# Deferring the softmax-denominator reciprocals and range limits of each head pair into the next pair's steps

A Trainium2 kernel in raw Bass, reviewed for correctness before it was run.

## The reference

~~~python
import numpy as np
import jax
import jax.numpy as jnp
def _softmax(x, axis=-1):
    return jax.nn.softmax(x, axis=axis)
def _gelu(x):
    return jax.nn.gelu(x, approximate=True)
def _silu(x):
    return jax.nn.silu(x)
def _sigmoid(x):
    return jax.nn.sigmoid(x)
def _layernorm(x, axis=-1, eps=1e-05):
    m = jnp.mean(x, axis=axis, keepdims=True)
    v = jnp.var(x, axis=axis, keepdims=True)
    return (x - m) / jnp.sqrt(v + eps)
def _scatter_add(tgt, idx, src, axis=0):
    return tgt.at[idx].add(src)
def _segment_sum(src, seg, n):
    return jax.ops.segment_sum(src, seg, n)
kernel_name = 'mk_xattn_seq_d1_seqx_r8_5d478d'
def setup_inputs(seed: int=0):
    np.random.seed(seed)
    _w = jnp.asarray
    def _rec_inputs():
        import jax
        import jax.numpy as jnp
        _rk = jax.random.key(seed)
        x = -0.0002928 + 1 * jax.random.normal(jax.random.fold_in(_rk, 1), (1, 1024, 128), jnp.float32)
        _lenS = 1024 - jax.random.randint(jax.random.fold_in(_rk, 7), (1,), 0, max(1, 1024 // 4) + 1, jnp.int32)
        _lenS2 = 6404 - jax.random.randint(jax.random.fold_in(_rk, 8), (1,), 0, max(1, 6404 // 4) + 1, jnp.int32)
        _ctx_1024P = jax.random.normal(jax.random.fold_in(_rk, 11), (1, 16, 128), jnp.float32)
        _ctx_1024c = jax.random.dirichlet(jax.random.fold_in(_rk, 511), 0.3 * jnp.ones((16,), jnp.float32), (1, 6404))
        _ctx_1024t = jnp.einsum('bsk,bkd->bsd', _ctx_1024c, _ctx_1024P)
        _ctx_1024t = _ctx_1024t * jax.lax.rsqrt(jnp.mean(jnp.square(_ctx_1024t)) + 1e-12) * 0.953939
        ctx_1024 = -1.39393e-06 + 0.999914 * (_ctx_1024t + 0.3 * jax.random.normal(jax.random.fold_in(_rk, 611), (1, 6404, 128), jnp.float32))
        return (x, ctx_1024)
    x, ctx_1024 = _rec_inputs()
    def _L0_xattn_setup():
        import jax, jax.numpy as jnp
        import numpy as np
        N_HEADS, D_MODEL, D_K, D_V = (16, 128, 64, 64)
        B, S = (2, 256)
        key = jax.random.key(seed)
        k = jax.random.split(key, 7)
        s = 1.0 / np.sqrt(D_MODEL)
        return {'input_Q': jax.random.normal(k[0], (B, S, D_MODEL), jnp.float32), 'input_K': jax.random.normal(k[1], (B, S, D_MODEL), jnp.float32), 'input_V': jax.random.normal(k[2], (B, S, D_MODEL), jnp.float32), 'W_Q': jax.random.normal(k[3], (D_MODEL, N_HEADS * D_K), jnp.float32) * s, 'W_K': jax.random.normal(k[4], (D_MODEL, N_HEADS * D_K), jnp.float32) * s, 'W_V': jax.random.normal(k[5], (D_MODEL, N_HEADS * D_V), jnp.float32) * s, 'W_O': jax.random.normal(k[6], (N_HEADS * D_V, D_MODEL), jnp.float32) * s}
    _L0_xattn_all = _L0_xattn_setup()
    _L0_xattn_in = {k: v for k, v in _L0_xattn_all.items() if k in ('W_Q', 'W_K', 'W_V', 'W_O')}
    del _L0_xattn_all
    return {'x': x, 'ctx_1024': ctx_1024, 'L0_xattn_W_Q': _L0_xattn_in['W_Q'], 'L0_xattn_W_K': _L0_xattn_in['W_K'], 'L0_xattn_W_V': _L0_xattn_in['W_V'], 'L0_xattn_W_O': _L0_xattn_in['W_O']}
def reference(x, ctx_1024, L0_xattn_W_Q, L0_xattn_W_K, L0_xattn_W_V, L0_xattn_W_O):
    import jax
    import jax.numpy as jnp
    def _L0_xattn_ref(input_Q, input_K, input_V, W_Q, W_K, W_V, W_O):
        import jax, jax.numpy as jnp
        import numpy as np
        N_HEADS, D_MODEL, D_K, D_V = (16, 128, 64, 64)
        B, S = (2, 256)
        b = input_Q.shape[0]
        Q = (input_Q @ W_Q).reshape(b, -1, N_HEADS, D_K).transpose(0, 2, 1, 3)
        K = (input_K @ W_K).reshape(b, -1, N_HEADS, D_K).transpose(0, 2, 1, 3)
        V = (input_V @ W_V).reshape(b, -1, N_HEADS, D_V).transpose(0, 2, 1, 3)
        scores = jnp.einsum('bhqd,bhkd->bhqk', Q, K) / np.sqrt(D_K)
        attn = jax.nn.softmax(scores, axis=-1)
        context = jnp.einsum('bhqk,bhkd->bhqd', attn, V)
        context = context.transpose(0, 2, 1, 3).reshape(b, -1, N_HEADS * D_V)
        out = context @ W_O + input_Q
        mu = jnp.mean(out, axis=-1, keepdims=True)
        var = jnp.var(out, axis=-1, keepdims=True)
        return (out - mu) / jnp.sqrt(var + 1e-05)
    x = _L0_xattn_ref(x, ctx_1024, ctx_1024, L0_xattn_W_Q, L0_xattn_W_K, L0_xattn_W_V, L0_xattn_W_O)
    return x
_drawn_inputs = setup_inputs
def setup_inputs(seed=0):
    import zlib
    import numpy as np
    out = dict(_drawn_inputs(seed))
    spreads = {}
    factors = {}
    for name, (base, spread) in spreads.items():
        noise = np.random.default_rng([zlib.crc32(name.encode()), seed]).standard_normal(out[name].shape)
        drawn = base * np.exp(spread * noise) if base else spread * noise
        out[name] = jnp.asarray(drawn.astype(out[name].dtype))
    for name, factor in factors.items():
        out[name] = (out[name] * factor).astype(out[name].dtype)
    return out
~~~

## The kernel before

This version passed the check below.

~~~python
import concourse.bass as bass
from concourse import mybir
from contextlib import ExitStack
F32 = mybir.dt.float32
F32R = mybir.dt.float32r
I32 = mybir.dt.int32
ALU = mybir.AluOpType
ACT = mybir.ActivationFunctionType
AX = mybir.AxisListType
def cross_attention_kernel(nc: bass.Bass, xT: bass.AP, x: bass.AP, ctxT: bass.AP, w_q: bass.AP,
                           w_k: bass.AP, w_v: bass.AP, w_o: bass.AP, out: bass.AP):
    D, NQ = xT.shape
    NK = ctxT.shape[1]
    HD = w_q.shape[1]
    DH = 64
    PAIRS = HD // (2 * DH)
    SCALE = float(DH) ** -0.5
    P = 128
    QH = 512
    NQH = NQ // QH
    QT = NQ // P
    CHUNKS = -(-NK // P)
    LAST_KEYS = NK - (CHUNKS - 1) * P
    BLOCK = 4
    BK = BLOCK * P
    FULL_BLOCKS = NK // BK
    TAIL_KEYS = NK - FULL_BLOCKS * BK
    TAIL_COLS = (CHUNKS - FULL_BLOCKS * BLOCK) * P
    RING = 3
    TAIL_SLOT = RING
    RING_COLS = RING * BK + TAIL_COLS
    LOOP_STEPS = RING * BLOCK
    LOOPS = FULL_BLOCKS // RING - 1
    FIRST_STRAIGHT = 1 + LOOPS * LOOP_STEPS
    assert CHUNKS % RING == 0 and FULL_BLOCKS % RING == 0 and PAIRS % 2 == 0
    EPS = 1e-5
    SUM_MOST, SUM_LEAST = 1e20, 1e-20
    Q_STEPS = [FIRST_STRAIGHT, FIRST_STRAIGHT + 1, FIRST_STRAIGHT + 2, FIRST_STRAIGHT + 4]
    K_NEXT_STEP = 4 * FULL_BLOCKS
    def slot_of(b):
        return TAIL_SLOT if b == FULL_BLOCKS else b % RING
    def straight_uses(last):
        uses = []
        for c in range(CHUNKS):
            if c % BLOCK == 0 and c // BLOCK < FULL_BLOCKS:
                uses.append((c, ("k", c // BLOCK + 1)))
            if not last and c in Q_STEPS:
                uses.append((c, ("q", Q_STEPS.index(c))))
            if not last and c == K_NEXT_STEP:
                uses.append((c, ("k", 0)))
        return uses
    PRO_USES = 5
    PAIR_USES = len(straight_uses(False))
    NEXT_STEP_USE = {last: {c: (n, w) for n, (c, w) in enumerate(straight_uses(last))} for last in (False, True)}
    ctx = ExitStack()
    with ctx:
        def sb(name, shape, dt=F32):
            return ctx.enter_context(nc.sbuf_tensor(name, shape, dt))
        def pb(name, shape):
            return ctx.enter_context(nc.psum_tensor(name, shape, F32))
        def sem(name):
            return ctx.enter_context(nc.semaphore(name))
        xT_sb = sb("xT_sb", [P, NQ])
        x_sb = sb("x_sb", [P, QT, D])
        wo_sb = sb("wo_sb", [P, PAIRS, D])
        wq_dup = sb("wq_dup", [P, 2, 2, 2, DH])
        wk_sb = sb("wk_sb", [P, 2, 2 * DH])
        wv_sb = sb("wv_sb", [P, 2, 2 * DH])
        ctx_ring = sb("ctx_ring", [P, RING_COLS])
        k_parts = sb("k_parts", [P, 2, RING_COLS], F32R)
        q_parts = sb("q_parts", [P, 2, 2, 2, NQ], F32R)
        probs = sb("probs", [P, max(RING * 2 * NQ, CHUNKS * P)])
        v_ring = sb("v_ring", [P, RING, 2 * DH])
        sums = sb("sums", [P, 2, 2, NQ])
        o_raw = sb("o_raw", [P, NQ])
        inv_sum = sb("inv_sum", [P, NQ])
        limits = sb("limits", [P, 2, PAIRS * NQH])
        attn = sb("attn", [P, PAIRS, NQ])
        y = sb("y", [P, QT, D])
        stats = sb("stats", [P, QT, 6])
        mean_var = sb("mean_var", [P, QT, 2])
        inv_var = sb("inv_var", [P, QT])
        rstd = sb("rstd", [P, QT])
        ones = sb("ones", [P, DH])
        extremes = sb("extremes", [P, 2])
        in_range = sb("in_range", [P, 2])
        exact = sb("exact", [P, 1])
        use_general = sb("use_general", [1, 1], I32)
        g_row = probs[:, 0:CHUNKS * P]
        g_w = sb("g_w", [P, 3, 2 * DH])
        g_q = sb("g_q", [P, P])
        g_k = sb("g_k", [P, BK])
        g_v = sb("g_v", [P, 2 * DH])
        g_p = sb("g_p", [P, P])
        g_pT = sb("g_pT", [P, P])
        g_acc = sb("g_acc", [P, P])
        g_max = sb("g_max", [P, 1])
        g_bias = sb("g_bias", [P, 1])
        g_sum = sb("g_sum", [P, 1])
        g_inv = sb("g_inv", [P, 1])
        identity = sb("identity", [P, P])
        p_view = probs[:, 0:RING * 2 * NQ].rearrange("p (s h q) -> p s h q", s=RING, h=2)
        s_ps = pb("s_ps", [P, 2, NQ])
        o_ps = pb("o_ps", [P, NQ])
        kq_ps = pb("kq_ps", [P, QH])
        v_ps = pb("v_ps", [P, QH])
        den_ps = [kq_ps, v_ps]
        x_loaded = sem("x_loaded")
        xres_loaded = sem("xres_loaded")
        w_loaded = [sem(f"w_loaded{i}") for i in range(2)]
        ctx_loaded = [sem(f"ctx_loaded{i}") for i in range(RING + 1)]
        consts_ready = sem("consts_ready")
        kq_proj_done = sem("kq_proj_done")
        kq_high_ready = sem("kq_high_ready")
        kq_split = sem("kq_split")
        v_proj_done = sem("v_proj_done")
        v_ready = sem("v_ready")
        scores_ready = sem("scores_ready")
        probs_ready = sem("probs_ready")
        sums_done = sem("sums_done")
        pv_done = sem("pv_done")
        o_raw_ready = sem("o_raw_ready")
        den_done = sem("den_done")
        inv_ready = sem("inv_ready")
        limits_done = sem("limits_done")
        norm_done = sem("norm_done")
        y_done = sem("y_done")
        add_done = sem("add_done")
        ln_step = sem("ln_step")
        inv_var_ready = sem("inv_var_ready")
        rstd_ready = sem("rstd_ready")
        ln_done = sem("ln_done")
        stored = sem("stored")
        identity_ready = sem("identity_ready")
        range_step = sem("range_step")
        exact_ready = sem("exact_ready")
        exact_counted = sem("exact_counted")
        choice_ready = sem("choice_ready")
        g_w_loaded = sem("g_w_loaded")
        g_ctx_loaded = sem("g_ctx_loaded")
        g_q_done = sem("g_q_done")
        g_q_ready = sem("g_q_ready")
        g_k_done = sem("g_k_done")
        g_k_ready = sem("g_k_ready")
        g_s_done = sem("g_s_done")
        g_taken = sem("g_taken")
        g_row_step = sem("g_row_step")
        g_exp_done = sem("g_exp_done")
        g_p_ready = sem("g_p_ready")
        g_vp_done = sem("g_vp_done")
        g_vp_ready = sem("g_vp_ready")
        g_pv_done = sem("g_pv_done")
        g_attn_done = sem("g_attn_done")
        PV_CREDIT, SUM_CREDIT = RING, 2 * RING
        def use(pair, n):
            return PRO_USES + PAIR_USES * pair + n + 1
        def k_use(b, last):
            return [n for n, (_, w) in enumerate(straight_uses(last)) if w == ("k", b)][0]
        def run_pairs(eng, body):
            body(0, 0, True, False)
            with eng.Fori(0, PAIRS // 2 - 1) as i:
                for parity in (1, 0):
                    body(2 * i + (1 if parity else 2), parity, False, False)
            body(PAIRS - 1, 1, False, True)
        def run_steps(eng, step):
            step(0, 0, False)
            with eng.Fori(0, LOOPS) as j:
                for k in range(1, 1 + LOOP_STEPS):
                    step(LOOP_STEPS * j + k, k, True)
            for c in range(FIRST_STRAIGHT, CHUNKS):
                step(c, c, False)
        def cols_of(k, looped):
            b = k // BLOCK
            s = b % RING if looped else slot_of(b)
            return s * BK + (k % BLOCK) * P
        G_CHUNKS_TAIL = CHUNKS - FULL_BLOCKS * BLOCK
        G_BLOCKS = FULL_BLOCKS + 1
        G_TAKES = G_BLOCKS + CHUNKS
        def g_loops(eng, per_pair, per_tile, per_head):
            with eng.Fori(0, PAIRS) as pair:
                per_pair(pair)
                with eng.Fori(0, QT) as t:
                    per_tile(pair, t)
                    for head in range(2):
                        per_head(pair, t, head, 2 * QT * pair + 2 * t + head)
        def g_blocks(eng, body):
            with eng.Fori(0, FULL_BLOCKS) as b:
                body(b, 0)
            body(FULL_BLOCKS, TAIL_SLOT)
        def g_nothing(*_):
            pass
        def if_general(eng, program):
            eng.wait_ge(choice_ready, 1)
            chosen = eng.value_load(use_general[0:1, 0:1], min_val=0, max_val=1)
            with eng.If(chosen > 0):
                program()
        block = ctx.enter_context(nc.Block())
        @block.sync
        def _(sp):
            def load_w(pair, parity):
                cols = bass.ds(pair * 2 * DH, 2 * DH)
                src_q = w_q[:, cols].rearrange("p (h n) -> p h n", h=2)
                for copy in range(2):
                    sp.dma_start(wq_dup[:, parity, :, copy, :], src_q).then_inc(w_loaded[parity], 16)
                sp.dma_start(wk_sb[:, parity, :], w_k[:, cols]).then_inc(w_loaded[parity], 16)
                sp.dma_start(wv_sb[:, parity, :], w_v[:, cols]).then_inc(w_loaded[parity], 16)
            def load_ctx(b, s):
                n = TAIL_KEYS if s == TAIL_SLOT else BK
                sp.dma_start(ctx_ring[:, s * BK:s * BK + n],
                             ctxT[:, bass.ds(b * BK, n)]).then_inc(ctx_loaded[s], 16)
            load_w(0, 0)
            sp.dma_start(xT_sb[:, :], xT).then_inc(x_loaded, 16)
            for b in range(RING):
                load_ctx(b, b)
            load_w(1, 1)
            load_ctx(FULL_BLOCKS, TAIL_SLOT)
            sp.dma_start(x_sb[:, :, :], x.rearrange("(t p) d -> p t d", p=P)).then_inc(xres_loaded, 16)
            sp.dma_start(wo_sb[:, :, :], w_o.rearrange("(t p) d -> p t d", p=P)).then_inc(xres_loaded, 16)
            def rest_of_pair(pair, loop_eng):
                with loop_eng.Fori(1, FULL_BLOCKS // RING) as j:
                    for s in range(RING):
                        sp.wait_ge(v_proj_done, CHUNKS * pair + BLOCK * RING * j + (BLOCK * (s - RING) + BLOCK))
                        load_ctx(RING * j + s, s)
            rest_of_pair(0, sp)
            with sp.Fori(0, PAIRS // 2 - 1) as i:
                for parity in (1, 0):
                    pair = 2 * i + (1 if parity else 2)
                    for b in range(RING):
                        sp.wait_ge(v_proj_done, CHUNKS * pair - CHUNKS + BLOCK * (b + FULL_BLOCKS - RING + 1))
                        load_ctx(b, b)
                    sp.wait_ge(v_proj_done, CHUNKS * pair)
                    load_w(pair + 1, 1 - parity)
                    load_ctx(FULL_BLOCKS, TAIL_SLOT)
                    rest_of_pair(pair, sp)
            for b in range(RING):
                sp.wait_ge(v_proj_done, CHUNKS * (PAIRS - 2) + BLOCK * (b + FULL_BLOCKS - RING + 1))
                load_ctx(b, b)
            sp.wait_ge(v_proj_done, CHUNKS * (PAIRS - 1))
            load_ctx(FULL_BLOCKS, TAIL_SLOT)
            rest_of_pair(PAIRS - 1, sp)
            def general():
                def load_weights(pair):
                    sp.wait_ge(g_taken, G_TAKES * 2 * QT * pair + 1)
                    for n, w in enumerate((w_q, w_k, w_v)):
                        sp.dma_start(g_w[:, n, :], w[:, bass.ds(pair * 2 * DH, 2 * DH)]).then_inc(g_w_loaded, 16)
                def load_blocks(pair, t, head, n):
                    for taken, step in ((0, 1), (G_BLOCKS, BLOCK)):
                        with sp.Fori(0, FULL_BLOCKS) as b:
                            sp.wait_ge(g_taken, G_TAKES * n + b * step + taken + 1)
                            sp.dma_start(ctx_ring[:, 0:BK], ctxT[:, bass.ds(b * BK, BK)]).then_inc(g_ctx_loaded, 16)
                g_loops(sp, load_weights, g_nothing, load_blocks)
            if_general(sp, general)
            out_t = out.rearrange("(t p) d -> p t d", p=P)
            for h in range(2):
                sp.wait_ge(ln_done, (h + 1) * QT // 2)
                ts = slice(h * QT // 2, (h + 1) * QT // 2)
                sp.dma_start(out_t[:, ts, :], y[:, ts, :]).then_inc(stored, 16)
            sp.wait_ge(stored, 32)
        @block.gpsimd
        def _(pool):
            nc.gpsimd.memset(ctx_ring[:, RING * BK + TAIL_KEYS:RING_COLS], 0.0).then_inc(consts_ready, 1)
            nc.gpsimd.memset(ones[:, :], 1.0).then_inc(consts_ready, 1)
            nc.gpsimd.memset(identity[:, :], 0.0).then_inc(identity_ready, 1)
            pool.wait_ge(identity_ready, 1)
            nc.gpsimd.affine_select(out=identity[:, :], in_=identity[:, :], compare_op=ALU.not_equal, fill=1.0,
                                    base=0, pattern=[[-1, P]], channel_multiplier=1).then_inc(identity_ready, 1)
            def pair_end(pair, parity, first, last):
                for h in range(NQH):
                    q = slice(h * QH, (h + 1) * QH)
                    pool.wait_ge(inv_ready, NQH * pair + h + 1)
                    pool.wait_ge(o_raw_ready, NQH * pair + h + 1)
                    nc.gpsimd.tensor_tensor(out=attn[:, bass.ds(pair, 1), q].rearrange("p a q -> p (a q)"),
                                            in0=o_raw[:, q], in1=inv_sum[:, q], op=ALU.mult).then_inc(norm_done, 1)
            run_pairs(pool, pair_end)
        @block.tensor
        def _(pe):
            pe.sem_inc(pv_done, PV_CREDIT)
            def project_k(b_slot, parity, uses_before, first_use=False):
                n = TAIL_COLS if b_slot == TAIL_SLOT else BK
                pe.wait_ge(kq_split, uses_before)
                nc.tensor.matmul(kq_ps[:, 0:n], wk_sb[:, parity, :], ctx_ring[:, b_slot * BK:b_slot * BK + n],
                                 start=True, stop=True).then_inc(kq_proj_done, 1)
            def project_q(n, parity, uses_before):
                head, h = n // NQH, n % NQH
                if uses_before is not None:
                    pe.wait_ge(kq_split, uses_before)
                nc.tensor.matmul(kq_ps[:, :], wq_dup[:, parity, head, :, :].rearrange("p c n -> p (c n)"),
                                 xT_sb[:, h * QH:(h + 1) * QH], start=True, stop=True).then_inc(kq_proj_done, 1)
            def project_v(cols, parity, before):
                if before is not None:
                    pe.wait_ge(v_ready, before)
                nc.tensor.matmul(v_ps[:, 0:2 * DH], ctx_ring[:, cols:cols + P], wv_sb[:, parity, :],
                                 start=True, stop=True).then_inc(v_proj_done, 1)
            def scores(cols, parity, exps_before):
                for head in range(2):
                    if exps_before is not None:
                        pe.wait_ge(probs_ready, exps_before + head + 1)
                    for h in range(NQH):
                        q = slice(h * QH, (h + 1) * QH)
                        for part in range(2):
                            last = nc.tensor.matmul(s_ps[:, head, q], k_parts[:, head, cols:cols + P],
                                                    q_parts[:, parity, head, part, q],
                                                    start=(part == 0), stop=(part == 1))
                    last.then_inc(scores_ready, 1)
            def pv(p_slot, start, stop):
                for h in range(NQH):
                    q = slice(h * QH, (h + 1) * QH)
                    for head in range(2):
                        rows = slice(head * DH, (head + 1) * DH)
                        last = nc.tensor.matmul(o_ps[rows, q], v_ring[:, p_slot, rows], p_view[:, p_slot, head, q],
                                                start=start, stop=stop)
                last.then_inc(pv_done, 1)
            pe.wait_ge(w_loaded[0], 64)
            pe.wait_ge(x_loaded, 16)
            for n in range(4):
                project_q(n, 0, n if n else None)
            pe.wait_ge(ctx_loaded[0], 16)
            project_k(0, 0, 4)
            project_v(0, 0, None)
            pe.wait_ge(kq_split, PRO_USES)
            scores(0, 0, None)
            def pair_body(pair, parity, first, last):
                step_uses = NEXT_STEP_USE[last]
                g0 = CHUNKS * pair
                if not first:
                    pe.wait_ge(inv_ready, NQH * pair)
                def step(c, k, looped):
                    following = k + 1
                    at_end = not looped and following == CHUNKS
                    g = g0 + c
                    if at_end:
                        if not last:
                            pe.wait_ge(kq_split, use(pair, PAIR_USES - 1))
                            scores(0, 1 - parity, 2 * g)
                    else:
                        if following % BLOCK == 0:
                            if looped:
                                pe.wait_ge(kq_split, use(pair, 0) + (c - k) // BLOCK + (k + 1) // BLOCK - 1)
                            else:
                                pe.wait_ge(kq_split, use(pair, k_use(following // BLOCK, last)))
                        scores(cols_of(following, looped), parity, 2 * g)
                    if looped and k % BLOCK == 0:
                        s = (k // BLOCK + 1) % RING
                        loops_before = (c - k) // LOOP_STEPS
                        pe.wait_ge(ctx_loaded[s], (loops_before + (k // BLOCK + 1) // RING + 1
                                                   + pair * (FULL_BLOCKS // RING)) * 16)
                        project_k(s, parity, use(pair, 0) + (c - k) // BLOCK + k // BLOCK - 1)
                    if not looped and c in step_uses:
                        n, (what, b) = step_uses[c]
                        if what == "q":
                            if b == 0:
                                pe.wait_ge(w_loaded[1 - parity], w_need(pair, parity, first))
                            project_q(b, 1 - parity, use(pair, n) - 1)
                        elif b == 0:
                            pe.wait_ge(ctx_loaded[0], (pair + 1) * (16 * (FULL_BLOCKS // RING)) + 16)
                            project_k(0, 1 - parity, use(pair, n) - 1)
                        else:
                            s = slot_of(b)
                            if s == TAIL_SLOT:
                                if first:
                                    pe.wait_ge(consts_ready, 2)
                                pe.wait_ge(ctx_loaded[s], pair * 16 + 16)
                            else:
                                pe.wait_ge(ctx_loaded[s], pair * (16 * (FULL_BLOCKS // RING)) + 16 * (b // RING + 1))
                            project_k(s, parity, use(pair, n) - 1)
                    if at_end:
                        if not last:
                            project_v(0, 1 - parity, g + 1)
                    else:
                        project_v(cols_of(following, looped), parity, g + 1)
                    if not looped and k == 0 and not first:
                        pe.wait_ge(o_raw_ready, NQH * pair)
                    pe.wait_ge(v_ready, g + 1)
                    if at_end and last:
                        pe.wait_ge(probs_ready, 2 * g + 2)
                    pv(k % RING, not looped and k == 0, at_end)
                run_steps(pe, step)
                pe.wait_ge(sums_done, 2 * (g0 + CHUNKS) + SUM_CREDIT)
                if first:
                    pe.wait_ge(consts_ready, 2)
                for h in range(NQH):
                    if h == 0:
                        pe.wait_ge(kq_split, use(pair, len(straight_uses(last)) - 1))
                    else:
                        pe.wait_ge(v_ready, g0 + CHUNKS + (0 if last else 1))
                    for head in range(2):
                        rows = slice(head * DH, (head + 1) * DH)
                        last_mm = nc.tensor.matmul(den_ps[h][rows, :], ones[:, :],
                                                   sums[:, parity, head, h * QH:(h + 1) * QH], start=True, stop=True)
                    last_mm.then_inc(den_done, 1)
            def w_need(pair, parity, first):
                return 64 if first else 32 * pair + (32 + 64 if parity else 64)
            run_pairs(pe, pair_body)
            pe.wait_ge(exact_ready, 1)
            nc.tensor.matmul(s_ps[0:1, 0, 0:1], exact[:, :], ones[:, 0:1], start=True, stop=True).then_inc(exact_counted, 1)
            def general():
                pe.wait_ge(identity_ready, 2)
                def queries(pair, t):
                    pe.wait_ge(g_w_loaded, 48 * pair + 48)
                    pe.wait_ge(g_taken, G_TAKES * 2 * QT * pair + G_TAKES * 2 * t + 1)
                    nc.tensor.matmul(kq_ps[:, 0:P], g_w[:, 0, :], xT_sb[:, bass.ds(t * P, P)],
                                     start=True, stop=True).then_inc(g_q_done, 1)
                def head_of_tile(pair, t, head, n):
                    rows = slice(head * DH, (head + 1) * DH)
                    def block_scores(b, slot):
                        if slot != TAIL_SLOT:
                            pe.wait_ge(g_ctx_loaded, n * (32 * FULL_BLOCKS) + b * 16 + 16)
                        pe.wait_ge(g_q_ready, QT * pair + t + 1)
                        pe.wait_ge(g_taken, G_TAKES * n + b + 1)
                        cols = TAIL_COLS if slot == TAIL_SLOT else BK
                        nc.tensor.matmul(kq_ps[:, 0:cols], g_w[:, 1, :], ctx_ring[:, slot * BK:slot * BK + cols],
                                         start=True, stop=True).then_inc(g_k_done, 1)
                        pe.wait_ge(g_k_ready, G_BLOCKS * n + b + 1)
                        nc.tensor.matmul(s_ps[:, 0, 0:cols], g_q[rows, :], g_k[rows, 0:cols],
                                         start=True, stop=True).then_inc(g_s_done, 1)
                    g_blocks(pe, block_scores)
                    def block_product(b, slot):
                        if slot != TAIL_SLOT:
                            pe.wait_ge(g_ctx_loaded, n * (32 * FULL_BLOCKS) + b * 16 + (16 * FULL_BLOCKS + 16))
                        for m in range(G_CHUNKS_TAIL if slot == TAIL_SLOT else BLOCK):
                            k = CHUNKS * n + BLOCK * b + m
                            pe.wait_ge(g_p_ready, k + 1)
                            cols = slot * BK + m * P
                            nc.tensor.matmul(v_ps[:, 0:2 * DH], ctx_ring[:, cols:cols + P], g_w[:, 2, :],
                                             start=True, stop=True)
                            nc.tensor.transpose(kq_ps[:, 0:P], g_p[:, :], identity[:, :]).then_inc(g_vp_done, 1)
                            pe.wait_ge(g_vp_ready, k + 1)
                            nc.tensor.matmul(o_ps[rows, 0:P], g_v[:, rows], g_pT[:, :],
                                             start=True, stop=True).then_inc(g_pv_done, 1)
                    g_blocks(pe, block_product)
                g_loops(pe, g_nothing, queries, head_of_tile)
                pe.wait_ge(g_attn_done, 2 * QT * PAIRS)
            if_general(pe, general)
            y_ps = s_ps[:, :, :].rearrange("p h q -> p (h q)")
            pe.wait_ge(norm_done, NQH * PAIRS)
            pe.wait_ge(xres_loaded, 32)
            for t in range(QT):
                for pair in range(PAIRS):
                    last = nc.tensor.matmul(y_ps[:, (t % 4) * QH + (t // 4) * D:(t % 4) * QH + (t // 4 + 1) * D],
                                            attn[:, pair, t * P:(t + 1) * P],
                                            wo_sb[:, pair, :], start=(pair == 0), stop=(pair == PAIRS - 1))
                if t >= 4 or True:
                    last.then_inc(y_done, 1)
        @block.scalar
        def _(act):
            def high_k(slot):
                n = TAIL_COLS if slot == TAIL_SLOT else BK
                cols = slice(slot * BK, slot * BK + n)
                nc.scalar.activation(k_parts[0:DH, 0, cols], kq_ps[0:DH, 0:n], ACT.Copy)
                nc.scalar.activation(k_parts[DH:P, 1, cols], kq_ps[DH:P, 0:n], ACT.Copy).then_inc(kq_high_ready, 1)
            def high_q(n, parity):
                head, h = n // NQH, n % NQH
                nc.scalar.activation(q_parts[:, parity, head, 0, h * QH:(h + 1) * QH], kq_ps[:, :],
                                     ACT.Copy).then_inc(kq_high_ready, 1)
            def exps(g, p_slot):
                act.wait_ge(pv_done, g + (PV_CREDIT - RING + 1))
                act.wait_ge(sums_done, 2 * g + (SUM_CREDIT - 2 * RING + 2))
                for head in range(2):
                    act.wait_ge(scores_ready, 2 * g + head + 1)
                    nc.scalar.activation(p_view[:, p_slot, head, :], s_ps[:, head, :], ACT.Exp,
                                         scale=SCALE).then_inc(probs_ready, 1)
            for n in range(4):
                act.wait_ge(kq_proj_done, n + 1)
                high_q(n, 0)
            act.wait_ge(kq_proj_done, PRO_USES)
            high_k(0)
            exps(0, 0)
            def pair_body(pair, parity, first, last):
                g0 = CHUNKS * pair
                step_uses = NEXT_STEP_USE[last]
                def step(c, k, looped):
                    at_end = not looped and k + 1 == CHUNKS
                    if not (at_end and last):
                        exps(g0 + c + 1, (k + 1) % RING)
                    if looped and k % BLOCK == 0:
                        act.wait_ge(kq_proj_done, use(pair, 0) + (c - k) // BLOCK + k // BLOCK)
                        high_k((k // BLOCK + 1) % RING)
                    if not looped and c in step_uses:
                        n, (what, b) = step_uses[c]
                        act.wait_ge(kq_proj_done, use(pair, n))
                        if what == "q":
                            high_q(b, 1 - parity)
                        else:
                            high_k(slot_of(b))
                run_steps(act, step)
                act.wait_ge(pv_done, g0 + CHUNKS + PV_CREDIT)
                for h in range(NQH):
                    if not first:
                        act.wait_ge(norm_done, NQH * (pair - 1) + h + 1)
                    nc.scalar.activation(o_raw[:, h * QH:(h + 1) * QH], o_ps[:, h * QH:(h + 1) * QH],
                                         ACT.Copy).then_inc(o_raw_ready, 1)
            run_pairs(act, pair_body)
            def general():
                def head_of_tile(pair, t, head, n):
                    def copy_k(b, slot):
                        cols = TAIL_COLS if slot == TAIL_SLOT else BK
                        act.wait_ge(g_k_done, G_BLOCKS * n + b + 1)
                        nc.scalar.activation(g_k[:, 0:cols], kq_ps[:, 0:cols], ACT.Copy).then_inc(g_k_ready, 1)
                    g_blocks(act, copy_k)
                    act.wait_ge(g_row_step, 5 * n + 2)
                    nc.scalar.activation(g_row[:, 0:NK], g_row[:, 0:NK], ACT.Exp, bias=g_bias[:, 0:1], scale=SCALE,
                                         accum_out=g_sum[:, 0:1]).then_inc(g_exp_done, 1)
                    def copy_vp(b, slot):
                        for m in range(G_CHUNKS_TAIL if slot == TAIL_SLOT else BLOCK):
                            act.wait_ge(g_vp_done, CHUNKS * n + BLOCK * b + m + 1)
                            nc.scalar.activation(g_v[:, :], v_ps[:, 0:2 * DH], ACT.Copy)
                            nc.scalar.activation(g_pT[:, :], kq_ps[:, 0:P], ACT.Copy).then_inc(g_vp_ready, 1)
                    g_blocks(act, copy_vp)
                g_loops(act, g_nothing, g_nothing, head_of_tile)
            if_general(act, general)
            act.wait_ge(inv_var_ready, 1)
            nc.scalar.activation(rstd[:, :], inv_var[:, :], ACT.Sqrt).then_inc(rstd_ready, 1)
        @block.vector
        def _(dve):
            dve.sem_inc(sums_done, SUM_CREDIT)
            def low_k(slot):
                n = TAIL_COLS if slot == TAIL_SLOT else BK
                cols = slice(slot * BK, slot * BK + n)
                nc.vector.tensor_tensor(out=k_parts[DH:P, 0, cols], in0=kq_ps[0:DH, 0:n],
                                        in1=k_parts[0:DH, 0, cols].bitcast(F32), op=ALU.subtract)
                nc.vector.tensor_tensor(out=k_parts[0:DH, 1, cols], in0=kq_ps[DH:P, 0:n],
                                        in1=k_parts[DH:P, 1, cols].bitcast(F32), op=ALU.subtract).then_inc(kq_split, 1)
            def low_q(n, parity):
                head, h = n // NQH, n % NQH
                q = slice(h * QH, (h + 1) * QH)
                nc.vector.tensor_tensor(out=q_parts[:, parity, head, 1, q], in0=kq_ps[:, :],
                                        in1=q_parts[:, parity, head, 0, q].bitcast(F32),
                                        op=ALU.subtract).then_inc(kq_split, 1)
            def take_v(g, slot):
                dve.wait_ge(v_proj_done, g + 1)
                dve.wait_ge(pv_done, g + (PV_CREDIT - RING + 1))
                nc.vector.tensor_copy(v_ring[:, slot, :], v_ps[:, 0:2 * DH]).then_inc(v_ready, 1)
            def add_sums(g, p_slot, parity, new, rows):
                for head in range(2):
                    dve.wait_ge(probs_ready, 2 * g + head + 1)
                    if new:
                        nc.vector.tensor_copy(sums[:, parity, head, :], p_view[:, p_slot, head, :]).then_inc(sums_done, 1)
                    else:
                        dve.wait_ge(sums_done, 2 * g + head + (SUM_CREDIT - 1))
                        nc.vector.tensor_tensor(out=sums[0:rows, parity, head, :], in0=sums[0:rows, parity, head, :],
                                                in1=p_view[0:rows, p_slot, head, :], op=ALU.add).then_inc(sums_done, 1)
            for n in range(4):
                dve.wait_ge(kq_high_ready, n + 1)
                low_q(n, 0)
            dve.wait_ge(kq_high_ready, PRO_USES)
            low_k(0)
            take_v(0, 0)
            add_sums(0, 0, 0, True, P)
            def pair_body(pair, parity, first, last):
                g0 = CHUNKS * pair
                step_uses = NEXT_STEP_USE[last]
                def step(c, k, looped):
                    at_end = not looped and k + 1 == CHUNKS
                    g = g0 + c + 1
                    if not (at_end and last):
                        take_v(g, (k + 1) % RING)
                        if at_end:
                            add_sums(g, 0, 1 - parity, True, P)
                        else:
                            add_sums(g, (k + 1) % RING, parity, False,
                                     LAST_KEYS if not looped and k + 2 == CHUNKS else P)
                    if looped and k % BLOCK == 0:
                        dve.wait_ge(kq_high_ready, use(pair, 0) + (c - k) // BLOCK + k // BLOCK)
                        low_k((k // BLOCK + 1) % RING)
                    if not looped and c in step_uses:
                        n, (what, b) = step_uses[c]
                        dve.wait_ge(kq_high_ready, use(pair, n))
                        if what == "q":
                            low_q(b, 1 - parity)
                        else:
                            low_k(slot_of(b))
                run_steps(dve, step)
                for h in range(NQH):
                    dve.wait_ge(den_done, NQH * pair + h + 1)
                    if not first:
                        dve.wait_ge(norm_done, NQH * (pair - 1) + h + 1)
                    nc.vector.reciprocal(inv_sum[:, h * QH:(h + 1) * QH], den_ps[h][:, :]).then_inc(inv_ready, 1)
                for h in range(NQH):
                    dve.wait_ge(inv_ready, NQH * pair + h + 1)
                    for n, extreme in enumerate((ALU.max, ALU.min)):
                        nc.vector.tensor_reduce(out=limits[:, n, bass.ds(NQH * pair + h, 1)],
                                                in_=inv_sum[:, h * QH:(h + 1) * QH],
                                                axis=AX.X, op=extreme).then_inc(limits_done, 1)
            run_pairs(dve, pair_body)
            dve.wait_ge(limits_done, 2 * NQH * PAIRS)
            for n, extreme in enumerate((ALU.max, ALU.min)):
                nc.vector.tensor_reduce(out=extremes[:, n:n + 1], in_=limits[:, n, :], axis=AX.X,
                                        op=extreme).then_inc(range_step, 1)
            dve.wait_ge(range_step, 2)
            for n, (bound, within) in enumerate(((1 / SUM_LEAST, ALU.is_le), (1 / SUM_MOST, ALU.is_ge))):
                nc.vector.tensor_scalar(out=in_range[:, n:n + 1], in0=extremes[:, n:n + 1], scalar1=bound, scalar2=None,
                                        op0=within).then_inc(range_step, 1)
            dve.wait_ge(range_step, 4)
            nc.vector.tensor_tensor(out=exact[:, :], in0=in_range[:, 0:1], in1=in_range[:, 1:2],
                                    op=ALU.mult).then_inc(exact_ready, 1)
            dve.wait_ge(exact_counted, 1)
            nc.vector.tensor_scalar(out=use_general[:, :], in0=s_ps[0:1, 0, 0:1], scalar1=P - 0.5, scalar2=None,
                                    op0=ALU.is_lt).then_inc(choice_ready, 1)
            def general():
                dve.wait_ge(norm_done, NQH * PAIRS)
                dve.sem_inc(g_taken, 1)
                nc.vector.memset(g_row[:, NK:CHUNKS * P], 0.0)
                def queries(pair, t):
                    dve.wait_ge(g_q_done, QT * pair + t + 1)
                    nc.vector.tensor_copy(g_q[:, :], kq_ps[:, 0:P]).then_inc(g_q_ready, 1)
                def head_of_tile(pair, t, head, n):
                    rows = slice(head * DH, (head + 1) * DH)
                    def take_scores(b, slot):
                        cols = TAIL_KEYS if slot == TAIL_SLOT else BK
                        dve.wait_ge(g_s_done, G_BLOCKS * n + b + 1)
                        nc.vector.tensor_copy(g_row[:, bass.ds(b * BK, cols)], s_ps[:, 0, 0:cols]).then_inc(g_taken, 1)
                    g_blocks(dve, take_scores)
                    dve.wait_ge(g_taken, G_TAKES * n + (G_BLOCKS + 1))
                    nc.vector.tensor_reduce(out=g_max[:, :], in_=g_row[:, 0:NK], axis=AX.X,
                                            op=ALU.max).then_inc(g_row_step, 1)
                    dve.wait_ge(g_row_step, 5 * n + 1)
                    nc.vector.tensor_scalar(out=g_bias[:, :], in0=g_max[:, :], scalar1=-SCALE, scalar2=None,
                                            op0=ALU.mult).then_inc(g_row_step, 1)
                    dve.wait_ge(g_exp_done, n + 1)
                    nc.vector.reciprocal(g_inv[:, :], g_sum[:, :]).then_inc(g_row_step, 1)
                    dve.wait_ge(g_row_step, 5 * n + 3)
                    nc.vector.tensor_scalar(out=g_row[:, 0:NK], in0=g_row[:, 0:NK], scalar1=g_inv[:, 0:1], scalar2=None,
                                            op0=ALU.mult).then_inc(g_row_step, 1)
                    dve.wait_ge(g_row_step, 5 * n + 4)
                    nc.vector.memset(g_acc[rows, :], 0.0).then_inc(g_row_step, 1)
                    def take_products(b, slot):
                        for m in range(G_CHUNKS_TAIL if slot == TAIL_SLOT else BLOCK):
                            nc.vector.tensor_copy(g_p[:, :], g_row[:, bass.ds(b * BK + m * P, P)]).then_inc(g_p_ready, 1)
                            dve.wait_ge(g_row_step, 5 * n + 5)
                            dve.wait_ge(g_pv_done, CHUNKS * n + BLOCK * b + m + 1)
                            dve.wait_ge(g_taken, G_TAKES * n + BLOCK * b + (G_BLOCKS + m + 1))
                            nc.vector.tensor_tensor(out=g_acc[rows, :], in0=g_acc[rows, :], in1=o_ps[rows, 0:P],
                                                    op=ALU.add).then_inc(g_taken, 1)
                    g_blocks(dve, take_products)
                    dve.wait_ge(g_taken, G_TAKES * n + (G_TAKES + 1))
                    nc.vector.tensor_copy(attn[rows, bass.ds(pair, 1), bass.ds(t * P, P)].rearrange("p a q -> p (a q)"),
                                          g_acc[rows, :]).then_inc(g_attn_done, 1)
                g_loops(dve, g_nothing, queries, head_of_tile)
            if_general(dve, general)
            y_ps = s_ps[:, :, :].rearrange("p h q -> p (h q)")
            dve.wait_ge(xres_loaded, 32)
            for t in range(QT):
                dve.wait_ge(y_done, min(t + 5, QT))
                nc.vector.tensor_tensor(out=y[:, t, :], in0=y_ps[:, (t % 4) * QH + (t // 4) * D:(t % 4) * QH + (t // 4 + 1) * D],
                                        in1=x_sb[:, t, :], op=ALU.add).then_inc(ln_step, 1)
            for t in range(QT):
                dve.wait_ge(ln_step, t + 1)
                nc.vector.bn_stats(stats[:, t, :], y[:, t, :]).then_inc(ln_step, 1)
            for t in range(QT):
                dve.wait_ge(ln_step, QT + t + 1)
                nc.vector.bn_aggr(mean_var[:, t, :], stats[:, t, :]).then_inc(ln_step, 1)
            dve.wait_ge(ln_step, 3 * QT)
            nc.vector.tensor_scalar(out=inv_var[:, :], in0=mean_var[:, :, 1], scalar1=EPS, scalar2=None,
                                    op0=ALU.add).then_inc(ln_step, 1)
            dve.wait_ge(ln_step, 3 * QT + 1)
            nc.vector.reciprocal(inv_var[:, :], inv_var[:, :]).then_inc(inv_var_ready, 1)
            dve.wait_ge(rstd_ready, 1)
            for t in range(QT):
                nc.vector.tensor_scalar(out=y[:, t, :], in0=y[:, t, :], scalar1=mean_var[:, t, 0:1],
                                        scalar2=rstd[:, t:t + 1], op0=ALU.subtract,
                                        op1=ALU.mult).then_inc(ln_done, 1)
def kernel(**inputs):
    import numpy as np
    import concourse.bacc as bacc
    from concourse import mybir as mb
    from concourse.bass_utils import run_bass_kernel_spmd
    x = np.asarray(inputs["x"])[0]
    context = np.asarray(inputs["ctx_1024"])[0]
    arrays = {
        "in_xT": np.ascontiguousarray(x.T),
        "in_x": np.ascontiguousarray(x),
        "in_ctxT": np.ascontiguousarray(context.T),
        "in_wq": np.ascontiguousarray(inputs["L0_xattn_W_Q"]),
        "in_wk": np.ascontiguousarray(inputs["L0_xattn_W_K"]),
        "in_wv": np.ascontiguousarray(inputs["L0_xattn_W_V"]),
        "in_wo": np.ascontiguousarray(inputs["L0_xattn_W_O"]),
    }
    nc = bacc.Bacc("TRN2", target_bir_lowering=False, num_devices=1)
    args = [nc.dram_tensor(n, a.shape, mb.dt.from_np(a.dtype), kind="ExternalInput").ap() for n, a in arrays.items()]
    out = nc.dram_tensor("out_0", x.shape, mb.dt.from_np(x.dtype), kind="ExternalOutput").ap()
    cross_attention_kernel(nc, *args, out)
    r = run_bass_kernel_spmd(nc, [arrays], core_ids=[0])
    return r.results[0]["out_0"].reshape(1, *x.shape)
~~~

## The change

At the end of a head pair the Vector engine now only copies the two denominator banks out of PSUM into `inv_sum`, so that TensorE gets `kq_ps` and `v_ps` back sooner. The reciprocals run in place in four 256-column pieces during late straight steps of the following pair. The two range reductions, now one maximum and one minimum per pair over all 1024 columns, follow them. The last pair has no successor and does this work directly after its copies.

~~~diff
--- before.py
+++ after.py
@@ -35,9 +35,12 @@
     assert CHUNKS % RING == 0 and FULL_BLOCKS % RING == 0 and PAIRS % 2 == 0
     EPS = 1e-5
     SUM_MOST, SUM_LEAST = 1e20, 1e-20
     Q_STEPS = [FIRST_STRAIGHT, FIRST_STRAIGHT + 1, FIRST_STRAIGHT + 2, FIRST_STRAIGHT + 4]
-    K_NEXT_STEP = 4 * FULL_BLOCKS
+    K_NEXT_STEP = BLOCK * FULL_BLOCKS
+    INV_PIECES = 4
+    INV_STEPS = [FIRST_STRAIGHT + 5, FIRST_STRAIGHT + 6, FIRST_STRAIGHT + 8, FIRST_STRAIGHT + 9]
+    LIMIT_STEPS = [FIRST_STRAIGHT + 10, FIRST_STRAIGHT + 12]
     def slot_of(b):
         return TAIL_SLOT if b == FULL_BLOCKS else b % RING
     def straight_uses(last):
         uses = []
@@ -73,9 +76,9 @@
         v_ring = sb("v_ring", [P, RING, 2 * DH])
         sums = sb("sums", [P, 2, 2, NQ])
         o_raw = sb("o_raw", [P, NQ])
         inv_sum = sb("inv_sum", [P, NQ])
-        limits = sb("limits", [P, 2, PAIRS * NQH])
+        limits = sb("limits", [P, 2, PAIRS])
         attn = sb("attn", [P, PAIRS, NQ])
         y = sb("y", [P, QT, D])
         stats = sb("stats", [P, QT, 6])
         mean_var = sb("mean_var", [P, QT, 2])
@@ -120,8 +123,9 @@
         sums_done = sem("sums_done")
         pv_done = sem("pv_done")
         o_raw_ready = sem("o_raw_ready")
         den_done = sem("den_done")
+        den_taken = sem("den_taken")
         inv_ready = sem("inv_ready")
         limits_done = sem("limits_done")
         norm_done = sem("norm_done")
         y_done = sem("y_done")
@@ -266,9 +270,9 @@
                                     base=0, pattern=[[-1, P]], channel_multiplier=1).then_inc(identity_ready, 1)
             def pair_end(pair, parity, first, last):
                 for h in range(NQH):
                     q = slice(h * QH, (h + 1) * QH)
-                    pool.wait_ge(inv_ready, NQH * pair + h + 1)
+                    pool.wait_ge(inv_ready, INV_PIECES * pair + (h + 1) * INV_PIECES // NQH)
                     pool.wait_ge(o_raw_ready, NQH * pair + h + 1)
                     nc.gpsimd.tensor_tensor(out=attn[:, bass.ds(pair, 1), q].rearrange("p a q -> p (a q)"),
                                             in0=o_raw[:, q], in1=inv_sum[:, q], op=ALU.mult).then_inc(norm_done, 1)
             run_pairs(pool, pair_end)
@@ -322,9 +326,9 @@
             def pair_body(pair, parity, first, last):
                 step_uses = NEXT_STEP_USE[last]
                 g0 = CHUNKS * pair
                 if not first:
-                    pe.wait_ge(inv_ready, NQH * pair)
+                    pe.wait_ge(den_taken, NQH * pair)
                 def step(c, k, looped):
                     following = k + 1
                     at_end = not looped and following == CHUNKS
                     g = g0 + c
@@ -538,8 +542,16 @@
                     else:
                         dve.wait_ge(sums_done, 2 * g + head + (SUM_CREDIT - 1))
                         nc.vector.tensor_tensor(out=sums[0:rows, parity, head, :], in0=sums[0:rows, parity, head, :],
                                                 in1=p_view[0:rows, p_slot, head, :], op=ALU.add).then_inc(sums_done, 1)
+            def invert_sums(pair, n):
+                w = NQ // INV_PIECES
+                dve.wait_ge(den_taken, NQH * pair + n * NQH // INV_PIECES + 1)
+                nc.vector.reciprocal(inv_sum[:, n * w:(n + 1) * w], inv_sum[:, n * w:(n + 1) * w]).then_inc(inv_ready, 1)
+            def find_limit(pair, n):
+                dve.wait_ge(inv_ready, INV_PIECES * pair + INV_PIECES)
+                nc.vector.tensor_reduce(out=limits[:, n, bass.ds(pair, 1)], in_=inv_sum[:, :], axis=AX.X,
+                                        op=(ALU.max, ALU.min)[n]).then_inc(limits_done, 1)
             for n in range(4):
                 dve.wait_ge(kq_high_ready, n + 1)
                 low_q(n, 0)
             dve.wait_ge(kq_high_ready, PRO_USES)
@@ -568,22 +580,25 @@
                         if what == "q":
                             low_q(b, 1 - parity)
                         else:
                             low_k(slot_of(b))
+                    if not first and not looped and c in INV_STEPS:
+                        invert_sums(pair - 1, INV_STEPS.index(c))
+                    if not first and not looped and c in LIMIT_STEPS:
+                        find_limit(pair - 1, LIMIT_STEPS.index(c))
                 run_steps(dve, step)
                 for h in range(NQH):
                     dve.wait_ge(den_done, NQH * pair + h + 1)
                     if not first:
                         dve.wait_ge(norm_done, NQH * (pair - 1) + h + 1)
-                    nc.vector.reciprocal(inv_sum[:, h * QH:(h + 1) * QH], den_ps[h][:, :]).then_inc(inv_ready, 1)
-                for h in range(NQH):
-                    dve.wait_ge(inv_ready, NQH * pair + h + 1)
-                    for n, extreme in enumerate((ALU.max, ALU.min)):
-                        nc.vector.tensor_reduce(out=limits[:, n, bass.ds(NQH * pair + h, 1)],
-                                                in_=inv_sum[:, h * QH:(h + 1) * QH],
-                                                axis=AX.X, op=extreme).then_inc(limits_done, 1)
+                    nc.vector.tensor_copy(inv_sum[:, h * QH:(h + 1) * QH], den_ps[h][:, :]).then_inc(den_taken, 1)
+                if last:
+                    for n in range(INV_PIECES):
+                        invert_sums(pair, n)
+                    for n in range(2):
+                        find_limit(pair, n)
             run_pairs(dve, pair_body)
-            dve.wait_ge(limits_done, 2 * NQH * PAIRS)
+            dve.wait_ge(limits_done, 2 * PAIRS)
             for n, extreme in enumerate((ALU.max, ALU.min)):
                 nc.vector.tensor_reduce(out=extremes[:, n:n + 1], in_=limits[:, n, :], axis=AX.X,
                                         op=extreme).then_inc(range_step, 1)
             dve.wait_ge(range_step, 2)
~~~

## The check

The check is the build for the chip, then a run in the instruction-level simulator with its race detector on. The run must end, and the outputs must be finite and agree with the reference within bounds. The ways it can end:

A. it passes
B. a data race: two accesses to the same memory (SBUF, PSUM or DRAM) that nothing orders, a PSUM bank conflict among them
C. a semaphore race: a wait that different increments can meet, or an increment or clear that is not ordered with a wait and can change what the wait sees
D. deadlock or hang: instructions wait on each other for ever, whether the build finds the cycle, the simulator stops, or the run times out
E. NaN or inf turns up in an output or on the way
F. wrong values: finite, but they differ from the reference by more than the check allows
G. a read of memory that was never written or still holds another tile's data, or an access out of bounds
H. the build refuses the kernel: no space, an operand or instruction that the hardware rules do not allow, or a check of the builder such as low-precision accumulation
I. the chip stops the program with an error

## The review, before the run

The numbers are NQ=1024, NK=6404, PAIRS=8, CHUNKS=51, FULL_BLOCKS=12, RING=3, LOOPS=3 and FIRST_STRAIGHT=37. INV_STEPS is therefore 42, 43, 45, 46 and LIMIT_STEPS is 47, 49. All lie in the straight range 37..50, so each piece is emitted once per pair. `K_NEXT_STEP` is still 48.

**PSUM denominators.** PE writes `den_ps[0]=kq_ps` and `den_ps[1]=v_ps`. DVE waits `den_done` at `NQH*pair+h+1` and copies with an increment of `den_taken`. PE opens the next pair with `pe.wait_ge(den_taken, NQH * pair)`. By then the earlier pairs have made exactly 2*pair increments. This sits at the same program position as the old `inv_ready` wait, so neither bank is overwritten while being read. Safe.

**In-place reciprocals.** `n * NQH // INV_PIECES + 1` gives 1, 1, 2, 2 for n=0..3. Pieces 0 and 1 wait for the first copy and pieces 2 and 3 for the second. The same-engine read after write is covered.

**Pool multiply.** The wait is `4*pair + 2*(h+1)`, so h=0 needs pieces 0 and 1 (columns 0..511) and h=1 needs all four. DVE may still be inverting columns 512..1023 while Pool reads 0..511; these are disjoint. `o_raw_ready` is unchanged.

**Reuse of `inv_sum` and `o_raw`.** The copy for pair p waits `norm_done` at `NQH*(pair-1)+h+1`, so Pool has finished reading that half. ACT's overwrite of `o_raw` has the same wait.

**Progress.** Pool's work on pair p-1 now needs DVE steps 42..46 of pair p. The reciprocals added there wait only on `den_taken`, which DVE has already incremented. ACT and DVE ask for that `norm_done` only after step 50, and PE's `o_raw_ready` wait comes in the next pair. There is no cycle.

**Counts.** Pairs 1..7 invert pairs 0..6, and the `if last:` block inverts pair 7. Totals are `den_taken` 16, `inv_ready` 32 and `limits_done` 16. They match Pool's final wait of 4*7+4 and `dve.wait_ge(limits_done, 2 * PAIRS)`. Each new count comes from one engine in program order, so no wait can be met by a different increment.

**Limits.** `[P, 2, PAIRS]` has every column 0..7 written before the final reductions. The dynamic index `pair - 1` ranges over 0..5 in the loop, and the last body uses constants 6 and 7. `find_limit` waits for all four pieces.

**Numerics.** The sum passes through an fp32 copy before the same reciprocal. Taking the extreme over 1024 columns instead of two halves gives the same range decision. In-place reciprocal has identical source and destination, as the kernel already does for `inv_var`.

**Least trusted place.** `find_limit(pair - 1, 1)` at step 49 reads all of `inv_sum`. The h=0 `tensor_copy` at pair end overwrites columns 0..511 on the same engine, and nothing waits on `limits_done` between them.
- The `den_done` behind that copy depends on `kq_split` from step 48 (step 44 in the last pair) and on `sums_done` from step 49's `add_sums`. Both are issued before the reduction.
- In the last pair, step 50 emits no DVE work, so the two instructions are adjacent.
- The old code had a whole pair of later waits between the matching read and write.

This is a write after read within one in-order queue: the reduction streams its input before the copy produces output. The Trainium skill page "VectorE: DVE Perf Modes" measures stale data for a same-engine read after write, which is the opposite direction. A detector that demands a completion wait for this order too would report it. That is the main way this version could fail.

Space, shapes and the semaphore total (one more) raise no concern.

A 76%, B 14%, C 1%, D 3%, E 1%, F 2%, G 1%, H 2%, I 0%.

Forecast: A

## The result

The version failed with a data race.

~~~text
RaceCondition: Single-core race (core 0)
WRITE(inv_sum) without proper synchronization with prior op READ(inv_sum) which is DVE instruction #380, but this WRITE is only synchronized with DVE instructions through #379.
Prior Instruction I-6993 : DVE TensorReduce out=[dt.float32@limits_set:R[DVE_tmp_6998][[16, 128], [1, 1]]] in=[dt.float32@inv_sum_set:[[1024, 128], [1, 1024]]] op=AluOpType.min axis=AxisListType.X  update:S[limits_done]++1
Current Instruction I-7021 : DVE TensorCopy wait:S[norm_done]>=R[DVE_tmp_6815] out=[dt.float32@inv_sum_set:[[1024, 128], [1, 512]]] in=[dt.float32@kq_ps_set:[[512, 128], [1, 512]]]  update:S[den_taken]++1
~~~

## The repair

A later version passed the same check. Against the failing version:

~~~diff
--- before.py
+++ after.py
@@ -590,6 +590,7 @@
                     dve.wait_ge(den_done, NQH * pair + h + 1)
                     if not first:
                         dve.wait_ge(norm_done, NQH * (pair - 1) + h + 1)
+                        dve.wait_ge(limits_done, 2 * pair)
                     nc.vector.tensor_copy(inv_sum[:, h * QH:(h + 1) * QH], den_ps[h][:, :]).then_inc(den_taken, 1)
                 if last:
                     for n in range(INV_PIECES):
~~~

## Why

**The two accesses.** In every pair body but the first, DVE runs `find_limit(pair - 1, LIMIT_STEPS.index(c))`. With FIRST_STRAIGHT = 37, LIMIT_STEPS is 47 and 49. The minimum at step 49 reads all 1024 columns of `inv_sum`. At pair end, `nc.vector.tensor_copy(inv_sum[:, h * QH:(h + 1) * QH], den_ps[h][:, :])` overwrites them. Before the change, `inv_sum` was written at pair end and read straight afterwards, and the next write came a pair later. The change moved the last read next to the next write.

**What the copy waits for.** The reported write is the h=0 copy: its input is `kq_ps` and it writes 512 columns.
- `den_done` at `NQH * pair + 1`: PE's denominator matmuls follow `kq_split` from step 48 and `sums_done` at `2 * (g0 + CHUNKS) + SUM_CREDIT`. The last of those increments comes from step 49's `add_sums`, head 1.
- `norm_done`: Pool's multiply of the h=0 half needs the first two reciprocals, at steps 42 and 43.
- Step 50's own waits (`v_proj_done`, `pv_done`, `probs_ready`) also reach back no later than step 49's `take_v` and `add_sums`.

In code order, step 49 issues `take_v`, the two `add_sums` instructions, then the reduction. The newest completion the copy can infer is therefore the second add, one instruction before the reduction.

**The numbers in the message.** Count DVE compute instructions in execution order.
- Prologue: 4 `low_q`, 2 in `low_k`, 1 `take_v`, 2 `add_sums`, making 9.
- Pair 0: 51 × 3 = 153 from the steps, 13 × 2 + 4 = 30 for splits and 2 copies, making 185. The running total is 194.
- Pair 1 through step 49: 150 from the steps, 30 for splits, 4 reciprocals and 2 reductions, making 186. The total is 380.

So #380 is pair 1's minimum reduction and #379 is step 49's second add. This is the message's "only synchronized with DVE instructions through #379". Pair 1 is the first trip of the loop's parity 1 body, which agrees with the register operands. The maximum at step 47 is covered, because steps 48 and 49 signal after it.

**The repair.** `dve.wait_ge(limits_done, 2 * pair)` is its only line. Pairs 0 to pair-1 contribute two increments each, so 2·pair is reached only when the minimum of pair-1 has completed. The increments come earlier in DVE's own queue, so the wait cannot deadlock. Pair 0 has no earlier limit reads, so `if not first:` is the right place.

This is a real completion order between reader and writer, so it cures the race. On the h=1 trip the value is already met, so the repeated wait adds nothing. The wait on the h=0 trip covers the h=1 half too, whose denominator matmuls in the last pair wait for nothing of DVE later than step 49's second add, also before the reduction.

**Not settled.** The run stopped at the first report, so the same hazard in later pairs is read from the code. Moving the second limit step earlier, so that a later signalled instruction follows it, would also seem to order the pair (not run).

## On a chip

No harm on a chip is shown. The Trainium skill page "VectorE: DVE Perf Modes" measures stale data between two instructions for a same-engine read after write, while this is a write after read. In pair 1 three other DVE instructions of step 50 lie between the two accesses; in the last pair they are adjacent, and nothing shown settles that case.

## The review in hindsight

The review found the exact pair of accesses and the missing order, then chose A at 76% against 14% for B. It worked out that `den_done` rests on step 48's `kq_split` and step 49's `add_sums`, and noted that "Both are issued before the reduction". That is the checker's own argument.

The step that went wrong was the weight given to "This is a write after read within one in-order queue: the reduction streams its input before the copy produces output." It took queue order as probably enough for the detector without support, although the check was stated to run with a race detector and the review itself named a detector that demands a completion wait as the main way to fail.

The code gave a hint. This kernel puts a completion wait between dependent DVE instructions, such as `dve.wait_ge(inv_ready, INV_PIECES * pair + INV_PIECES)` before the reduction, there for a read after write. `limits_done` was already incremented by each reduction but waited on only once, after all pairs. The review also observed that the old code had a whole pair of waits between read and write, so the earlier pass said nothing for the new spacing.

Its remark that the two instructions are adjacent in the last pair is right, but adjacency was not needed: the report came from pair 1, with step 50's work in between.

## What to carry to other kernels

When work on a buffer is deferred, list the last reader before each next write again, including readers on the writer's own engine. For each one, trace the writer's waits back to the newest instruction whose completion they prove, and compare its position with the reader's. In this run the race detector did not accept in-order issue on DVE as ordering a write after a read: the completion of the reader, or of a later DVE compute instruction, had to reach the writer through waits. A later DMA's semaphore gives no such proof about what an earlier DMA moves on SDMA engines where the later one posts no increment. Spacing that kept the old version clean proves nothing once the read has moved.
